# A change to a kernel

A Trainium2 kernel in raw Bass. Each change is traced through the code before it is run; then its result is given, and at the end why.

## The inputs

From the reference program:

~~~python
kernel_name = 'mk_adaln_d1_jaxref_r4_345ef3'
~~~

The reference program's inputs, by name, type and shape:

~~~text
L0_attn_x: float32 [16, 512, 256]
L0_attn_w_qkv: float32 [256, 768]
L0_attn_w_proj: float32 [256, 256]
L0_attn_b_proj: float32 [256]
L0_ffn_router_weight: float32 [16, 256]
L0_ffn_router_bias: float32 [16]
L0_ffn_w_gate: float32 [16, 128, 256]
L0_ffn_w_up: float32 [16, 128, 256]
L0_ffn_w_down: float32 [16, 256, 128]
L0_c: float32 [16, 256]
L0_wmod: float32 [256, 1536]
~~~

## The kernel

This version passes the check below. Parts that the changes do not touch are left out, as marked.

~~~python
from contextlib import ExitStack
import numpy as np
import concourse.bass as bass
from concourse import mybir
ALU = mybir.AluOpType
ACT = mybir.ActivationFunctionType
F32 = mybir.dt.float32
F32R = mybir.dt.float32r
BF16 = mybir.dt.bfloat16
AX_X = mybir.AxisListType.X
P = 128
BATCH, SEQ, DIM = 16, 512, 256
HEADS, HD = 16, 16
EXPERTS, INNER = 16, 128
GROUPS, TOP_GROUPS, TOP_K = 4, 2, 4
ROUTED_SCALE = 2.5
EPS = 1e-5
TILES = SEQ // P
KC = DIM // P
PAIRS = HEADS // 2
STRIP = 64
MROW = 48
OG = 4
SCALE = HD ** -0.5
NEG = -1e9
S_FILLS = 7
T_FILLS = 3
KT_AT = {0: 0, 1: SEQ, 3: SEQ + 3 * P, 2: 2 * SEQ}
PROBS = 2 * SEQ + 2 * P
ROUTER_STEPS = 36
EXPERT_W = 2 * KC * INNER + DIM
PRODUCTS = ((0, 0), (0, 1), (1, 0))
HALF = SEQ // 2
UNITS = 2 * EXPERTS
IN_TAIL = 12
class Signal:
    def __init__(self, sem, per):
        self.sem, self.per = sem, per
    def at(self, b, k):
        return b * self.per + k
def wait(eng, signal, b, k):
    value = signal.at(b, k)
    if isinstance(value, int) and value <= 0:
        return
    eng.wait_ge(signal.sem, value)
def wait_apart(eng, signal, b, k, passed):
    wait(eng, signal, b, k)
    eng.sem_inc(passed.sem, 1)
def build(nc, x, wqkv, wproj, bproj, rw, rbias, wex, ct, wmod, cosq, sinq, tril_bias, ident, pick, out):
    with ExitStack() as ctx:
        def sb(name, shape, dt=F32):
            return ctx.enter_context(nc.sbuf_tensor(name, shape, dt))
        def ps(name, shape):
            return ctx.enter_context(nc.psum_tensor(name, shape, F32))
        def signal(name, per):
            return Signal(ctx.enter_context(nc.semaphore(name)), per)
# ... lines 57 to 59 left out
        w_part = [sb(n, [P, EXPERTS, EXPERT_W], F32R) for n in ("w_high", "w_low")]
# ... lines 61 to 65 left out
        pick_r = sb("pick_r", [2 * EXPERTS, EXPERTS], F32R)
# ... lines 67 to 75 left out
        QT = sb("QT", [P, PAIRS, SEQ], F32R)
        KT = sb("KT", [P, PAIRS, SEQ], F32R)
        V = sb("V", [P, TILES, HEADS, HD + 1])
        probs = sb("probs", [P, 2, PROBS])
        OT = sb("OT", [P, HEADS // OG, SEQ])
# ... lines 81 to 86 left out
        mt = sb("mt", [P, TILES, P])
        cT = sb("cT", [2 * EXPERTS, SEQ], F32R)
        modA = sb("modA", [P, 4])
        modB = sb("modB", [P, 4])
# ... lines 91 to 95 left out
        before = sb("before", [P, TILES * GROUPS * GROUPS])
# ... lines 97 to 100 left out
        QS, KS = stacks[:, 0], stacks[:, 1]
# ... lines 102 to 105 left out
        R = work[:, :, :].rearrange("p s n -> p (s n)").rearrange("p (i n) -> p i n", i=16)
        w_mod = [flat[:, 0:6 * DIM], OT[:, :, :].rearrange("p g n -> p (g n)")[:, 0:6 * DIM]]
        c_sb, c_e, c_d, c_r, c_s = (flat[:, 6 * DIM + i * 32:6 * DIM + i * 32 + 32] for i in range(5))
        gfin = flat[0:BATCH, 6 * DIM + 160:9 * DIM + 160].rearrange("p (t n) -> p t n", t=3)
        g16, sg16 = work[0:BATCH, 0, :], work[0:BATCH, 1, :]
        b16 = o_tok[0:BATCH, 0, :]
        stage = [t[:, :, :].rearrange("p t d -> p (t d)")[:, 0:EXPERT_W] for t in (x1, x1_prev)]
        ps_s = ps("ps_s", [P, 2, SEQ])
        ps_t = ps("ps_t", [P, 2, SEQ])
        ps_o = ps("ps_o", [P, SEQ])
        ps_g = ps("ps_g", [P, SEQ])
        ps_y = ps("ps_y", [P, SEQ])
        ps_c = ps("ps_c", [P, SEQ])
        gate_dram = nc.dram_tensor("gate_dram", (BATCH, 3, DIM), F32).ap()
        weights_in = signal("weights_in", 0)
        consts_in = signal("consts_in", 0)
        mod_in = signal("mod_in", 0)
        expert_in = [signal(f"expert_in{i}", 0) for i in range(2)]
        w_high_done = signal("w_high_done", 0)
        w_low_done = signal("w_low_done", 0)
        setup_v = signal("setup_v", 0)
        o_cleared = signal("o_cleared", 0)
# ... lines 128 to 132 left out
        xres_loaded = signal("xres_loaded", 16)
        prev_copied = signal("prev_copied", 16)
        gates_loaded = signal("gates_loaded", 32)
        gateb_loaded = signal("gateb_loaded", 16)
        stored = signal("stored", 32)
        consts_set = signal("consts_set", 3)
        s_filled = signal("s_filled", PAIRS * S_FILLS)
        t_filled = signal("t_filled", HEADS * T_FILLS)
        pv_done = signal("pv_done", HEADS)
        g_done, u_done, c_done = (signal(n, UNITS) for n in ("g_done", "u_done", "c_done"))
        d_done = signal("d_done", UNITS)
        h1_tr = signal("h1_tr", KC)
        o_tr = signal("o_tr", TILES)
        qkv_done = signal("qkv_done", TILES)
        on_tr = signal("on_tr", 2)
        proj_done = signal("proj_done", 2)
        h2_tr = signal("h2_tr", KC)
        logits_done = signal("logits_done", 1)
        c_tr = signal("c_tr", 1)
        stack_tr = signal("stack_tr", 4 * TILES)
        exp_done = signal("exp_done", HEADS * T_FILLS)
        ot_ready = signal("ot_ready", HEADS // OG)
        tanh_done = signal("tanh_done", UNITS)
        a_high_done = signal("a_high_done", UNITS)
        a_low_done = signal("a_low_done", UNITS)
        h2_high = signal("h2_high", KC)
        h2_low = signal("h2_low", KC)
        h1_ready = signal("h1_ready", KC)
        rounded = signal("rounded", 2 * TILES)
        v_ready = signal("v_ready", TILES)
        on_ready = signal("on_ready", 2)
        stack_ready = signal("stack_ready", 4 * TILES)
        h2_ready = signal("h2_ready", KC)
        rexp_done = signal("rexp_done", 1)
        ct_ready = signal("ct_ready", 1)
        s_used = signal("s_used", PAIRS * S_FILLS)
        m_high = signal("m_high", PAIRS)
        m_ready = signal("m_ready", PAIRS)
        gt_done, gu_done, a_ready = (signal(n, UNITS) for n in ("gt_done", "gu_done", "a_ready"))
        ln1 = signal("ln1", 4)
        ln2 = signal("ln2", 4)
        mod_a = signal("mod_a", 1)
        mod_b = signal("mod_b", 1)
        linv = signal("linv", TILES)
        o_tok_ready = signal("o_tok_ready", TILES)
        roped = signal("roped", TILES)
        low_ready = signal("low_ready", TILES)
        ga_mul = signal("ga_mul", 2)
# ... lines 181 to 191 left out
        LAST = BATCH - 1
        def every_batch(eng, first, middle, last):
            first(0)
            with eng.Fori(1, LAST) as b:
                middle(b)
            last(LAST)
        block = ctx.enter_context(nc.Block())
        def after_pair(p):
            first = (5 * p + 1) // 2
            return list(range(first, (5 * p + 6) // 2))
        assert [u for p in range(PAIRS) for u in after_pair(p)] == list(range(UNITS - IN_TAIL))
        @block.sync
        def _(sp):
            def dram_x(b):
                return x[b].rearrange("(t p) d -> p t d", p=P)
            def gate_rows(b, lo, hi):
                src = gate_dram[b, lo:hi, :]
                return bass.AP(src.tensor, src.offset, [[0, P], [DIM, hi - lo], [1, DIM]]) if isinstance(b, int) \
                    else gate_dram[bass.ds(b, 1), lo:hi, :].broadcast_to([P, hi - lo, DIM])
            sp.dma_start(x_in[:], dram_x(0)).then_inc(x_loaded.sem, 16)
            sp.dma_start(c_sb, ct).then_inc(mod_in.sem, 16)
            for c in range(KC):
                sp.dma_start(w_mod[c], wmod[:, c, :]).then_inc(mod_in.sem, 16)
            sp.dma_start(b16, bproj.broadcast_to([BATCH, DIM])).then_inc(mod_in.sem, 16)
            sp.dma_start(idn[:], ident).then_inc(consts_in.sem, 16)
            sp.dma_start(cos_t[:], cosq).then_inc(consts_in.sem, 16)
            sp.dma_start(sin_t[:], sinq).then_inc(consts_in.sem, 16)
            sp.dma_start(mask[:], tril_bias).then_inc(consts_in.sem, 16)
            sp.dma_start(pick_f[:], pick).then_inc(consts_in.sem, 16)
            sp.dma_start(rb[:], rbias.broadcast_to([P, EXPERTS])).then_inc(consts_in.sem, 16)
            sp.dma_start(w_qkv[:], wqkv).then_inc(weights_in.sem, 16)
            sp.dma_start(w_proj[:], wproj).then_inc(weights_in.sem, 16)
# ... lines 224 to 233 left out
            def set_aside(b):
                wait(sp, x1_ready, b, 2)
                wait(sp, ln2, b, 4)
                wait(sp, stored, b - 1, 32)
                sp.dma_start(x1_prev[:], x1[:]).then_inc(prev_copied.sem, 16)
                wait(sp, y_ready, b - 1, 2)
                sp.dma_start(gate_b[:], gate_rows(b, 1, 2).rearrange("p o d -> p (o d)")).then_inc(gateb_loaded.sem, 16)
            def store(b):
                dst = out[b].rearrange("(t p) d -> p t d", p=P)
                for f in range(2):
                    wait(sp, out_ready, b, f + 1)
                    sp.dma_start(dst[:, 2 * f:2 * f + 2, :], x1_prev[:, 2 * f:2 * f + 2, :]).then_inc(stored.sem, 16)
# ... lines 246 to 262 left out
            store(LAST)
            sp.wait_ge(stored.sem, 32 * BATCH)
        @block.tensor
        def _(pe):
            mm = nc.tensor.matmul
            def fill_s(b, p, k):
                f = p * S_FILLS + k
                wait(pe, s_used, b, f - 1)
                bank = ps_s[:, f % 2, :]
                if k == S_FILLS - 1:
                    wait(pe, m_ready, b, p + 1)
                    for t in range(TILES):
                        ins = nc.tensor.transpose(bank[:, t * P:(t + 1) * P], mt[:, t, :], idn[:])
                else:
                    r0 = STRIP * (k // 3)
                    for qt, at, n in (((3, 0, SEQ),), ((2, 0, 3 * P),), ((0, 0, 2 * P), (1, 2 * P, 2 * P)))[k % 3]:
                        ins = mm(bank[:, at:at + n], QT[r0:r0 + MROW, p, qt * P:(qt + 1) * P],
                                 KT[r0:r0 + MROW, p, 0:n], start=True, stop=True)
                ins.then_inc(s_filled.sem, 1)
            def fill_t(b, h, k):
                f = h * T_FILLS + k
                if k == 0 and h % 2 == 0:
                    wait(pe, s_used, b, (h // 2 + 1) * S_FILLS)
                wait(pe, exp_done, b, f - 1)
                if f < 2:
                    wait(pe, ct_ready, b - 1, 1)
                bank = ps_t[:, f % 2, :]
                r0, p = STRIP * (h % 2), h // 2
                for kt, at, q0 in (((0, 0, 0),), ((3, 2 * P, 2 * P), (1, 0, P)), ((2, 0, 2 * P),))[k]:
                    ins = mm(bank[:, at:at + SEQ - q0], KT[r0:r0 + STRIP, p, kt * P:(kt + 1) * P],
                             QT[r0:r0 + STRIP, p, q0:SEQ], start=True, stop=True)
                ins.then_inc(t_filled.sem, 1)
            def values(b, h):
# ... lines 296 to 302 left out
                for kt in range(TILES):
                    n = SEQ - kt * P
                    ins = mm(ps_o[r0:r0 + HD + 1, kt * P:SEQ], V[:, kt, h, :], probs[:, h % 2, KT_AT[kt]:KT_AT[kt] + n],
                             start=kt == 0, stop=kt == TILES - 1)
                ins.then_inc(pv_done.sem, 1)
            def gate_or_up(b, u, which):
                e, t0 = u % EXPERTS, HALF * (u // EXPERTS)
                n = 0
                for c in range(KC):
                    w0 = (KC * which + c) * INNER
                    for a, x_ in PRODUCTS:
                        n += 1
                        ins = mm(ps_g[:, which * HALF:(which + 1) * HALF], w_part[a][:, e, w0:w0 + INNER],
                                 h2_part[x_][:, c, t0:t0 + HALF], start=n == 1, stop=n == KC * len(PRODUCTS))
                ins.then_inc((g_done, u_done)[which].sem, 1)
            def gate(b, u):
                if u == 0:
                    wait(pe, h2_low, b, KC)
                wait(pe, gu_done, b, u)
                gate_or_up(b, u, 0)
            def up(b, u):
                wait(pe, tanh_done, b, u + 1)
                wait(pe, gt_done, b, u + 1)
                gate_or_up(b, u, 1)
            def weight(b, u):
                if u == 0:
                    wait(pe, ct_ready, b, 1)
                wait(pe, a_ready, b, u)
                t0 = HALF * (u // EXPERTS)
                mm(ps_c[:, 0:HALF], pick_r[:, u % EXPERTS:u % EXPERTS + 1].broadcast_to([2 * EXPERTS, P]),
                   cT[:, t0:t0 + HALF], start=True, stop=True).then_inc(c_done.sem, 1)
            def down(b, u):
                e = u % EXPERTS
                wait(pe, a_low_done, b, u + 1)
                if e == 0:
                    if u:
                        wait(pe, y_ready, b, 1)
                    else:
                        wait(pe, y_ready, b - 1, 2)
                for t in range(2):
                    for n, (a, w) in enumerate(PRODUCTS):
                        ins = mm(ps_y[:, t * DIM:(t + 1) * DIM], a_part[a][:, u % 2, t * P:(t + 1) * P],
                                 w_part[w][:, e, 2 * KC * INNER:EXPERT_W], start=e == 0 and t == 0 and n == 0,
                                 stop=e == EXPERTS - 1 and n == len(PRODUCTS) - 1, skip_group_check=True)
                ins.then_inc(d_done.sem, 1)
            def unit(b, u):
                gate(b, u)
                up(b, u)
                weight(b, u)
                if u:
                    down(b, u - 1)
            def attention(b, moe):
                m = b - 1
                wait(pe, stack_ready, b, 4 * TILES)
                for k in range(S_FILLS):
                    fill_s(b, 0, k)
                for p in range(PAIRS):
                    h0, h1, more = 2 * p, 2 * p + 1, p + 1 < PAIRS
                    u = after_pair(p)
                    if more:
                        fill_s(b, p + 1, 0)
                    fill_t(b, h0, 0)
                    if moe:
                        gate(m, u[0])
                    if more:
                        fill_s(b, p + 1, 1)
                    fill_t(b, h0, 1)
                    if moe:
                        up(m, u[0])
                    if more:
                        fill_s(b, p + 1, 2)
                    fill_t(b, h0, 2)
                    if more:
                        fill_s(b, p + 1, 3)
                    if moe:
                        weight(m, u[0])
                        if u[0]:
                            down(m, u[0] - 1)
                    if more:
                        fill_s(b, p + 1, 4)
                    if p:
                        values(b, h0 - 1)
                    if more:
                        fill_s(b, p + 1, 5)
                    fill_t(b, h1, 0)
                    if moe:
                        gate(m, u[1])
                    fill_t(b, h1, 1)
                    if moe:
                        up(m, u[1])
                    fill_t(b, h1, 2)
                    if moe:
                        weight(m, u[1])
                        down(m, u[1] - 1)
                    if more:
                        fill_s(b, p + 1, 6)
                    values(b, h0)
                    if moe:
                        for v in u[2:]:
                            unit(m, v)
                values(b, HEADS - 1)
            def h1_transposes(b):
                wait(pe, ln1, b, 4)
                for c in range(KC):
                    bank = ps_s[:, c, :]
                    for t in range(TILES):
                        ins = nc.tensor.transpose(bank[:, t * P:(t + 1) * P], x_in[:, t, c * P:(c + 1) * P], idn[:])
                    ins.then_inc(h1_tr.sem, 1)
            def qkv(b, t):
                if t == 0:
                    wait(pe, h1_ready, b, KC)
                wait(pe, roped, b, t)
                wait(pe, v_ready, b, t)
                hT = [h1T[:, c, t * P:(t + 1) * P] for c in range(KC)]
                for c in range(KC):
                    mm(ps_s[:, 0, :], hT[c], w_qkv[:, c, 0:2 * DIM], start=c == 0, stop=c == KC - 1)
                at = (t % 2) * DIM
                for c in range(KC):
                    ins = mm(ps_s[:, 1, at:at + DIM], hT[c], w_qkv[:, c, 2 * DIM:3 * DIM], start=c == 0, stop=c == KC - 1)
                ins.then_inc(qkv_done.sem, 1)
            def stack(b, t):
# ... lines 424 to 437 left out
            def o_transposes(b, t):
                if t == 0:
                    wait(pe, ot_ready, b, HEADS // OG)
                if t:
                    wait(pe, o_tok_ready, b, t)
                for g in range(HEADS // OG):
                    ins = nc.tensor.transpose(ps_o[:, g * P:(g + 1) * P], OT[:, g, t * P:(t + 1) * P], idn[:])
                ins.then_inc(o_tr.sem, 1)
            def on_transposes(b, f):
                wait(pe, o_tok_ready, b, TILES)
                if f:
                    wait(pe, x1_ready, b, 1)
                for t in (2 * f, 2 * f + 1):
                    for c in range(KC):
                        at = (t % 2) * DIM + c * P
                        ins = nc.tensor.transpose(ps_o[:, at:at + P], o_tok[:, t, c * P:(c + 1) * P], idn[:])
                    if t % 2:
                        ins.then_inc(on_tr.sem, 1)
            def project(b, f):
                wait(pe, on_ready, b, f + 1)
                for t in (2 * f, 2 * f + 1):
                    for c in range(KC):
                        ins = mm(ps_o[:, (t % 2) * DIM:(t % 2 + 1) * DIM], onT[:, c, t * P:(t + 1) * P],
                                 w_proj[:, c, :], start=c == 0, stop=c == KC - 1)
                ins.then_inc(proj_done.sem, 1)
            def h2_transposes(b, c):
                if c == 0:
                    wait(pe, ln2, b, 4)
                wait(pe, h2_ready, b, c)
                for t in range(TILES):
                    ins = nc.tensor.transpose(ps_o[:, t * P:(t + 1) * P], x_in[:, t, c * P:(c + 1) * P], idn[:])
                ins.then_inc(h2_tr.sem, 1)
            def logits(b):
                wait(pe, h2_ready, b, KC)
                for t in range(TILES):
                    for c in range(KC):
                        ins = mm(ps_o[:, t * EXPERTS:(t + 1) * EXPERTS], h2T[:, c, t * P:(t + 1) * P],
                                 w_router[:, c, :], start=c == 0, stop=c == KC - 1)
                ins.then_inc(logits_done.sem, 1)
            def weight_transposes(b):
                wait(pe, router, b, ROUTER_STEPS)
                for t in range(TILES):
                    ins = nc.tensor.transpose(ps_o[0:2 * EXPERTS, t * P:(t + 1) * P], cs[:, t, :], idn[:])
                ins.then_inc(c_tr.sem, 1)
            def tail(b, moe, more):
                n, m = b + 1, b - 1
                def units(*us):
                    if moe:
                        for u in us:
                            unit(m, UNITS - IN_TAIL + u)
# ... lines 488 to 522 left out
                if moe:
                    down(m, UNITS - 1)
                h2_transposes(b, 0)
                if more:
                    stack(n, 3)
                h2_transposes(b, 1)
                logits(b)
                weight_transposes(b)
            pe.wait_ge(mod_in.sem, 64)
            pe.wait_ge(setup_v.sem, 3)
            scT = c_s.rearrange("p (c b) -> p c b", c=KC)
            for i, (a, col) in enumerate([(1, 0), (1, 1), (0, 0), (0, 1), (4, 0), (4, 1), (3, 0), (3, 1)]):
                for c in range(KC):
                    ins = mm(ps_c[:, i * BATCH:(i + 1) * BATCH], w_mod[c][:, a * DIM + col * P:a * DIM + (col + 1) * P],
                             scT[:, c, :], start=c == 0, stop=c == KC - 1)
            ins.then_inc(setup_t.sem, 1)
            pe.wait_ge(o_cleared.sem, 1)
            for i, a in enumerate((2, 5)):
                for c in range(KC):
                    ins = mm(ps_o[0:BATCH, i * DIM:(i + 1) * DIM], scT[:, c, :], w_mod[c][:, a * DIM:(a + 1) * DIM],
                             start=c == 0, stop=c == KC - 1)
            ins.then_inc(setup_t.sem, 1)
            pe.wait_ge(consts_in.sem, 96)
# ... lines 546 to 551 left out
            def batch(b, moe, more):
                attention(b, moe)
                tail(b, moe, more)
            every_batch(pe, lambda b: batch(b, False, True), lambda b: batch(b, True, True),
                        lambda b: batch(b, True, False))
            for u in range(UNITS):
                unit(LAST, u)
            down(LAST, UNITS - 1)
        @block.scalar
        def _(ac):
            def copy(dst, src):
                return nc.scalar.activation(dst, src, ACT.Copy)
            def exps(b, h, k):
                f = h * T_FILLS + k
                wait(ac, t_filled, b, f + 1)
                if k == 0:
                    wait(ac, pv_done, b, h - 1)
                at, n = ((0, SEQ), (SEQ, SEQ), (2 * SEQ, 2 * P))[k]
                nc.scalar.activation(probs[:, h % 2, at:at + n], ps_t[:, f % 2, 0:n], ACT.Exp, scale=SCALE)\
                    .then_inc(exp_done.sem, 1)
            def high(b, u):
                wait(ac, a_ready, b, u + 1)
                if u >= 2:
                    wait(ac, d_done, b, u - 1)
                else:
                    wait(ac, d_done, b - 1, UNITS)
                copy(a_part[0][:, u % 2, :], act[:, u % 2, :]).then_inc(a_high_done.sem, 1)
            def tanh(b, u):
                wait(ac, g_done, b, u + 1)
                if u >= 2:
                    wait(ac, a_low_done, b, u - 1)
                else:
                    wait(ac, a_low_done, b - 1, UNITS)
                nc.scalar.activation(act[:, u % 2, :], ps_g[:, 0:HALF], ACT.Tanh, scale=0.5).then_inc(tanh_done.sem, 1)
            def unit(b, u):
                if u:
                    high(b, u - 1)
                tanh(b, u)
            def o_out(b, g):
                wait(ac, pv_done, b, OG * (g + 1))
                wait(ac, stack_tr, b, 4 * TILES)
                copy(OT[:, g, :], ps_o[:]).then_inc(ot_ready.sem, 1)
            def attention(b, moe):
                m = b - 1
                for p in range(PAIRS):
                    u = after_pair(p)
                    exps(b, 2 * p, 0)
                    if moe:
                        unit(m, u[0])
                    exps(b, 2 * p, 1)
                    exps(b, 2 * p, 2)
                    if p and (2 * p - 1) % OG == OG - 1:
                        o_out(b, (2 * p - 1) // OG)
                    exps(b, 2 * p + 1, 0)
                    if moe:
                        unit(m, u[1])
                    exps(b, 2 * p + 1, 1)
                    exps(b, 2 * p + 1, 2)
                    if moe:
                        for v in u[2:]:
                            unit(m, v)
                o_out(b, HEADS // OG - 1)
            def h1_out(b):
                wait(ac, mod_a, b, 1)
                wait(ac, pv_done, b - 1, HEADS)
                for c in range(KC):
                    wait(ac, h1_tr, b, c + 1)
                    nc.scalar.activation(h1T[:, c, :], ps_s[:, c, :], ACT.Identity,
                                         scale=modA[:, c:c + 1], bias=modA[:, 2 + c:3 + c]).then_inc(h1_ready.sem, 1)
            def v_out(b, t):
                wait(ac, qkv_done, b, t + 1)
                wait(ac, pv_done, b - 1, HEADS)
                copy(V[:, t, :, 0:HD], ps_s[:, 1, (t % 2) * DIM:(t % 2 + 1) * DIM].rearrange("p (h d) -> p h d", d=HD))\
                    .then_inc(v_ready.sem, 1)
            def round_qk(b, t):
                wait(ac, rope_sum, b, t + 1)
                wait(ac, stack_tr, b, 4 * t)
                if t == 0:
                    wait(ac, o_tr, b - 1, TILES)
                src = work[:, 0, :].rearrange("p (s h d) -> p s h d", s=2, d=HD)
                for i, (dst, step) in enumerate(((QS, 2), (KS, 1))):
                    view = dst[:, :, 0:MROW].rearrange("p h (s d) -> p s h d", d=HD)[:, 0:step + 1:step]
                    nc.scalar.activation(view.bitcast(F32R), src[:, i:i + 1].broadcast_to([P, 2, HEADS, HD]), ACT.Copy)\
                        .then_inc(rounded.sem, 1)
            def stack_out(b, t):
                for k in range(4):
                    f = 4 * t + k
                    wait(ac, stack_tr, b, f + 1)
                    if t == 0 and k == 0:
                        wait(ac, t_filled, b - 1, HEADS * T_FILLS)
                    dst = (QT, KT)[k // 2][:, 4 * (k % 2):4 * (k % 2) + 4, t * P:(t + 1) * P]
                    copy(dst, ps_t[:, f % 2, :].rearrange("p (j n) -> p j n", j=4)).then_inc(stack_ready.sem, 1)
            def on_out(b, f):
                wait(ac, on_tr, b, f + 1)
                src = ps_o[:].rearrange("p (t c n) -> p c t n", t=2, c=KC)
                dst = onT[:, :, 2 * f * P:(2 * f + 2) * P].rearrange("p c (t n) -> p c t n", t=2)
                copy(dst, src).then_inc(on_ready.sem, 1)
            def h2_out(b, c):
                if c == 0:
                    wait(ac, mod_b, b, 1)
                    if not (isinstance(b, int) and b == LAST):
                        wait(ac, qkv_done, b + 1, TILES)
                    wait(ac, u_done, b - 1, UNITS)
                wait(ac, h2_tr, b, c + 1)
                nc.scalar.activation(h2T[:, c, :], ps_o[:], ACT.Identity,
                                     scale=modB[:, c:c + 1], bias=modB[:, 2 + c:3 + c]).then_inc(h2_ready.sem, 1)
                wait(ac, h2_ready, b, c + 1)
                copy(h2_part[0][:, c, :], h2T[:, c, :]).then_inc(h2_high.sem, 1)
            def tail(b, moe, more):
                n, m = b + 1, b - 1
                def units(*us):
                    if moe:
                        for u in us:
                            unit(m, UNITS - IN_TAIL + u)
# ... lines 666 to 696 left out
                if moe:
                    high(m, UNITS - 1)
                h2_out(b, 0)
                if more:
                    stack_out(n, 3)
                h2_out(b, 1)
                wait(ac, logits_done, b, 1)
                nc.scalar.activation(R[:, 0, :], ps_o[:, 0:TILES * EXPERTS], ACT.Exp, scale=-1.0)\
                    .then_inc(rexp_done.sem, 1)
                wait(ac, c_tr, b, 1)
                wait(ac, c_done, b - 1, UNITS)
                copy(cT[:], ps_o[0:2 * EXPERTS, :]).then_inc(ct_ready.sem, 1)
            ac.wait_ge(mod_in.sem, 64)
            nc.scalar.activation(c_e, c_sb, ACT.Exp, scale=-1.0).then_inc(setup_a.sem, 1)
            ac.wait_ge(setup_p.sem, 5)
            ac.wait_ge(gates_out.sem, 16)
            h1_out(0)
            for t in range(TILES):
                v_out(0, t)
                round_qk(0, t)
                stack_out(0, t)
            for e in range(EXPERTS):
                ac.wait_ge(expert_in[e % 2].sem, 16 * (e // 2 + 1))
                copy(w_part[0][:, e, :], stage[e % 2]).then_inc(w_high_done.sem, 1)
            def batch(b, moe, more):
                attention(b, moe)
                tail(b, moe, more)
            every_batch(ac, lambda b: batch(b, False, True), lambda b: batch(b, True, True),
                        lambda b: batch(b, True, False))
            for u in range(UNITS):
                unit(LAST, u)
            high(LAST, UNITS - 1)
        @block.vector
        def _(ve):
            tt, ts, stt = nc.vector.tensor_tensor, nc.vector.tensor_scalar, nc.vector.scalar_tensor_tensor
            def row_max(b, p, k):
                f = p * S_FILLS + k
                wait_apart(ve, s_filled, b, f + 1, ve_passed)
                h = 2 * p + k // 3
                for qt, at in (((3, 0),), ((2, 0),), ((0, 0), (1, 2 * P)))[k % 3]:
                    n = (qt + 1) * P
                    ins = nc.vector.tensor_tensor_reduce(
                        out=ps_s[:, f % 2, at:at + n], in0=ps_s[:, f % 2, at:at + n], in1=mask[:, SEQ - n:SEQ], scale=1.0,
                        scalar=-3.0e38, op0=ALU.add, op1=ALU.max, accum_out=mmax[:, h, qt:qt + 1])
                ins.then_inc(s_used.sem, 1)
            def maxima(b, p):
                wait(ve, s_used, b, p * S_FILLS + 6)
                wait(ve, s_filled, b, p * S_FILLS)
                src = mmax[:, 2 * p:2 * p + 2, :]
                dst = mt[:, :, :].rearrange("p t (h r) -> p h t r", h=2)
                high, low = dst[:, :, :, MROW:MROW + 1], dst[:, :, :, MROW + 1:MROW + 2]
                src = src.unsqueeze(3)
                ts(high.bitcast(F32R), src, -1.0, None, ALU.mult).then_inc(m_high.sem, 1)
                wait(ve, m_high, b, p + 1)
                stt(out=low.bitcast(F32R).rearrange("p h t o -> p h (t o)"), in0=src.rearrange("p h t o -> p h (t o)"),
                    scalar=-1.0, in1=high.rearrange("p h t o -> p h (t o)"), op0=ALU.mult, op1=ALU.subtract)\
                    .then_inc(m_ready.sem, 1)
            def maxima_in(b, p):
                f = p * S_FILLS + S_FILLS - 1
                wait(ve, s_filled, b, f + 1)
                tt(QT[:, p, :], ps_s[:, f % 2, :], QT[:, p, :].bitcast(F32), ALU.add).then_inc(s_used.sem, 1)
            def gate_tanh(b, u):
                wait(ve, tanh_done, b, u + 1)
                buf = act[:, u % 2, :]
                stt(out=buf, in0=buf, scalar=1.0, in1=ps_g[:, 0:HALF], op0=ALU.add, op1=ALU.mult)\
                    .then_inc(gt_done.sem, 1)
            def gate_up(b, u):
                wait(ve, u_done, b, u + 1)
                wait(ve, gt_done, b, u + 1)
                buf = act[:, u % 2, :]
                tt(buf, buf, ps_g[:, HALF:SEQ], ALU.mult).then_inc(gu_done.sem, 1)
            def weigh(b, u):
                wait(ve, c_done, b, u + 1)
                wait(ve, gu_done, b, u + 1)
                buf = act[:, u % 2, :]
                tt(buf, buf, ps_c[:, 0:HALF], ALU.mult).then_inc(a_ready.sem, 1)
                if u % EXPERTS == 0 and u:
                    scaled(b, 0)
            def unit(b, u):
                gate_tanh(b, u)
                gate_up(b, u)
                weigh(b, u)
            def scaled(b, f):
                wait(ve, d_done, b, EXPERTS * (f + 1))
                if f == 0:
                    wait(ve, gateb_loaded, b, 16)
                    wait(ve, out_ready, b - 1, 2)
                else:
                    wait(ve, out_ready, b, 1)
                tt(y_sb[:, :].rearrange("p (t d) -> p t d", t=2), ps_y[:].rearrange("p (t d) -> p t d", t=2),
                   gate_b[:, :].unsqueeze(1).broadcast_to([P, 2, DIM]), ALU.mult).then_inc(y_ready.sem, 1)
            def norm(b, src, dst, sig, rs, first):
                if first:
                    for t in range(TILES):
                        ins = nc.vector.bn_stats(stats[:, t, :], src[:, t, :])
                    ins.then_inc(sig.sem, 1)
                    wait_apart(ve, sig, b, 1, ve_passed)
# ... lines 794 to 798 left out
                else:
                    wait(ve, rs, b, 1)
                    for t in range(TILES):
                        ins = ts(dst[:, t, :], src[:, t, :], mv[:, t, 0:1], rstd[:, t:t + 1], ALU.subtract, ALU.mult)
                    ins.then_inc(sig.sem, 1)
            def norm1(b, first):
                if first:
                    wait(ve, x_loaded, b, 16)
                    wait(ve, rstd2, b - 2, 1)
                norm(b, x_in, x_in, ln1, rstd1, first)
            def attention(b, moe, more):
                m = b - 1
                def reds(*ks):
                    if p + 1 < PAIRS:
                        for k in ks:
                            row_max(b, p + 1, k)
                for k in range(S_FILLS - 1):
                    row_max(b, 0, k)
                maxima(b, 0)
                maxima_in(b, 0)
                for p in range(PAIRS):
                    u = after_pair(p)
                    reds(0, 1)
                    if moe:
                        gate_tanh(m, u[0])
                    reds(2, 3)
                    if moe:
                        gate_up(m, u[0])
                    reds(4)
                    if moe:
                        weigh(m, u[0])
                    reds(5)
                    if p + 1 < PAIRS:
                        maxima(b, p + 1)
                    if moe:
                        gate_tanh(m, u[1])
                        gate_up(m, u[1])
                        weigh(m, u[1])
                    if p + 1 < PAIRS:
                        maxima_in(b, p + 1)
                    if moe:
                        for v in u[2:]:
                            unit(m, v)
                    if more and p == 2:
                        norm1(b + 1, True)
                    if more and p == 4:
                        norm1(b + 1, False)
                    if more and p == 5:
                        wait(ve, h1_ready, b, KC)
                        nc.vector.tensor_copy(modA[:], mods_of(b + 1, 0)).then_inc(mod_a.sem, 1)
                    if p == 5:
                        wait(ve, h2_ready, b - 1, KC)
                        nc.vector.tensor_copy(modB[:], mods_of(b, 4)).then_inc(mod_b.sem, 1)
            def mods_of(b, lo):
                if isinstance(b, int):
                    return mods[:, b, lo:lo + 4]
                return mods[:, bass.ds(b, 1), lo:lo + 4].rearrange("p o n -> p (o n)")
            def o_token(b, t):
                wait(ve, o_tr, b, t + 1)
                wait(ve, on_tr, b - 1, 2)
                src = ps_o[:].rearrange("p (h r) -> p h r", r=32)
                nc.vector.reciprocal(lin[:, t % 2, :].unsqueeze(2), src[:, :, HD:HD + 1]).then_inc(linv.sem, 1)
                wait(ve, linv, b, t + 1)
                tt(o_tok[:, t, :].rearrange("p (h d) -> p h d", d=HD), src[:, :, 0:HD],
                   lin[:, t % 2, :].unsqueeze(2).broadcast_to([P, HEADS, HD]), ALU.mult).then_inc(o_tok_ready.sem, 1)
            def rope(b, t):
                wait(ve, qkv_done, b, t + 1)
                wait(ve, low_ready, b, t)
                wait(ve, rounded, b, 2 * t)
                wait(ve, rope_sum, b, t)
                src = ps_s[:, 0, :].rearrange("p (h s d) -> p h s d", s=2, d=HD // 2)
                c = work[:, 1, :].rearrange("p (h s d) -> p h s d", s=2, d=HD // 2)
                full = [P, 2 * HEADS, 2, HD // 2]
                tt(work[:, 0, :].rearrange("p (g d) -> p g d", d=HD // 2),
                   ps_s[:, 0, :].rearrange("p (g d) -> p g d", d=HD // 2),
                   cos_t[:, t:t + 1, :].broadcast_to([P, 4 * HEADS, HD // 2]), ALU.mult)
                tt(c, src[:, :, ::-1, :], sin_t[:, t:t + 1, :, :].broadcast_to(full), ALU.mult).then_inc(roped.sem, 1)
            def low_qk(b, t):
                wait(ve, rounded, b, 2 * t + 2)
                src = work[:, 0, :].rearrange("p (s h d) -> p s h d", s=2, d=HD)
                tt(QS[:, :, HD:2 * HD].bitcast(F32R), src[:, 0], QS[:, :, 0:HD], ALU.subtract)
                tt(KS[:, :, 2 * HD:3 * HD].bitcast(F32R), src[:, 1], KS[:, :, 0:HD], ALU.subtract)\
                    .then_inc(low_ready.sem, 1)
            def residual(b, f):
# ... lines 883 to 886 left out
                t1 = y_sb[:, :].rearrange("p (t d) -> p t d", t=2)
                tt(view, view, gates[:, 1:2, :].broadcast_to([P, 2, DIM]), ALU.add).then_inc(xg_add.sem, 1)
                wait(ve, proj_done, b, f + 1)
                wait(ve, x1_ready, b, f)
                wait(ve, out_ready, b - 1, 1)
                tt(t1, ps_o[:].rearrange("p (t d) -> p t d", t=2), gates[:, 0:1, :].broadcast_to([P, 2, DIM]),
                   ALU.mult).then_inc(ga_mul.sem, 1)
                wait(ve, ga_mul, b, f + 1)
                wait(ve, xg_add, b, f + 1)
                tt(view, view, t1, ALU.add).then_inc(x1_ready.sem, 1)
            def h2_rest(b, c):
                wait(ve, h2_high, b, c + 1)
                tt(h2_part[1][:, c, :], h2T[:, c, :], h2_part[0][:, c, :].bitcast(F32), ALU.subtract)\
                    .then_inc(h2_low.sem, 1)
            def route(b):
                k = [0]
                def step(ins, then=wait):
                    k[0] += 1
                    ins.then_inc(router.sem, 1)
                    then(ve, router, b, k[0])
                G = GROUPS
# ... lines 908 to 968 left out
            def tail(b, moe, more):
                n, m = b + 1, b - 1
                def units(*us):
                    if moe:
                        for u in us:
                            unit(m, UNITS - IN_TAIL + u)
# ... lines 975 to 994 left out
                wait(ve, x1_ready, b, 2)
                norm(b, x1, x_in, ln2, rstd2, True)
                if more:
                    rope(n, 2)
# ... lines 999 to 1013 left out
                route(b)
            nc.vector.memset(ps_o[:], 0.0).then_inc(o_cleared.sem, 1)
            ve.wait_ge(setup_a.sem, 1)
            ts(c_d, c_e, 1.0, None, ALU.add).then_inc(setup_v.sem, 1)
            ve.wait_ge(setup_v.sem, 1)
            nc.vector.reciprocal(c_r, c_d).then_inc(setup_v.sem, 1)
            ve.wait_ge(setup_v.sem, 2)
            tt(c_s, c_r, c_sb, ALU.mult).then_inc(setup_v.sem, 1)
            ve.wait_ge(setup_t.sem, 1)
            src = ps_c[:, 0:8 * BATCH].rearrange("p (i b) -> p b i", i=8)
            for i, add in enumerate((1.0, 0.0, 1.0, 0.0)):
                ins = ts(mods[:, :, 2 * i:2 * i + 2], src[:, :, 2 * i:2 * i + 2], add, None, ALU.add)
            ins.then_inc(setup_v.sem, 1)
            ve.wait_ge(setup_t.sem, 2)
            ts(g16, ps_o[0:BATCH, :], 0.0, 2.0, ALU.is_ge, ALU.mult).then_inc(setup_v.sem, 1)
            ve.wait_ge(setup_v.sem, 5)
            ts(g16, g16, -1.0, None, ALU.add).then_inc(setup_v.sem, 1)
            ts(sg16, ps_o[0:BATCH, :], -1.0, None, ALU.mult).then_inc(setup_v.sem, 1)
            ve.wait_ge(setup_v.sem, 7)
            stt(out=sg16, in0=sg16, scalar=0.25, in1=ps_o[0:BATCH, :], op0=ALU.max, op1=ALU.max).then_inc(setup_v.sem, 1)
            ve.wait_ge(setup_v.sem, 8)
            tt(gfin[:, 0:2, :].rearrange("p t n -> p (t n)"), g16, sg16, ALU.mult).then_inc(setup_v.sem, 1)
            ve.wait_ge(setup_v.sem, 9)
            tt(gfin[:, 2, :], gfin[:, 0, :], b16, ALU.mult).then_inc(setup_v.sem, 1)
            ve.wait_ge(consts_in.sem, 96)
            ve.wait_ge(setup_v.sem, 10)
            nc.vector.tensor_copy(pick_r[:], pick_f[:]).then_inc(setup_v.sem, 1)
            nc.vector.memset(pfx[:], 0.0).then_inc(setup_v.sem, 1)
            ve.wait_ge(setup_v.sem, 12)
            ve.wait_ge(setup_p.sem, 5)
            norm1(0, True)
            norm1(0, False)
            nc.vector.tensor_copy(modA[:], mods[:, 0, 0:4]).then_inc(mod_a.sem, 1)
# ... lines 1047 to 1049 left out
            for e in range(EXPERTS):
                ve.wait_ge(w_high_done.sem, e + 1)
                tt(w_part[1][:, e, :], stage[e % 2], w_part[0][:, e, :].bitcast(F32), ALU.subtract)\
                    .then_inc(w_low_done.sem, 1)
            def batch(b, moe, more):
                attention(b, moe, more)
                tail(b, moe, more)
            every_batch(ve, lambda b: batch(b, False, True), lambda b: batch(b, True, True),
                        lambda b: batch(b, True, False))
            for u in range(UNITS):
# ... lines 1060 to 1063 left out
            def mask_probs(b, h):
                wait_apart(po, exp_done, b, T_FILLS * (h + 1), po_passed)
                buf = probs[:, h % 2, :]
                a = bass.AP(buf.tensor, buf.offset, [buf.ap[0], [SEQ, 3], [1, P]])
                po.affine_select(out=a, in_=a, compare_op=ALU.is_ge, fill=0.0, base=0,
                                 pattern=[[0, 3], [1, P]], channel_multiplier=-1).then_inc(masked.sem, 1)
                d = probs[:, h % 2, KT_AT[3]:KT_AT[3] + P]
                po.affine_select(out=d, in_=d, compare_op=ALU.is_ge, fill=0.0, base=0,
                                 pattern=[[1, P]], channel_multiplier=-1).then_inc(masked.sem, 1)
            def rope_add(b, t):
                wait(po, roped, b, t + 1)
                po.tensor_tensor(work[:, 0, :], work[:, 0, :], work[:, 1, :], ALU.add).then_inc(rope_sum.sem, 1)
            def inv_std(b, sig, rs):
                wait(po, sig, b, 3)
                po.tensor_tensor(rstd[:], vare[:], half[:], ALU.pow).then_inc(rs.sem, 1)
            def low(b, u):
                wait(po, a_high_done, b, u + 1)
                po.tensor_tensor(a_part[1][:, u % 2, :], act[:, u % 2, :], a_part[0][:, u % 2, :].bitcast(F32),
                                 ALU.subtract).then_inc(a_low_done.sem, 1)
                if u == EXPERTS:
                    add_stream(b, 0)
            def add_stream(b, f):
                if f == 0:
                    wait(po, prev_copied, b, 16)
                wait(po, y_ready, b, f + 1)
                x_ = x1_prev[:, 2 * f:2 * f + 2, :].rearrange("p t d -> p (t d)")
                po.tensor_tensor(x_, x_, y_sb[:], ALU.add).then_inc(out_ready.sem, 1)
            def stack_constants(b):
                wait_apart(po, o_tr, b - 1, TILES, po_passed)
                po.memset(QS[:, :, MROW:STRIP], 0.0).then_inc(consts_set.sem, 1)
                po.memset(KS[:, :, MROW:MROW + 2], 1.0).then_inc(consts_set.sem, 1)
                po.memset(KS[:, :, MROW + 2:STRIP], 0.0).then_inc(consts_set.sem, 1)
            def attention(b, moe, more):
                m = b - 1
                for p in range(PAIRS):
                    u = after_pair(p)
                    if moe and u[0]:
                        low(m, u[0] - 1)
                    mask_probs(b, 2 * p)
                    if moe:
                        low(m, u[1] - 1)
                    mask_probs(b, 2 * p + 1)
                    if moe:
                        for v in u[2:]:
                            low(m, v - 1)
                    if more and p == 3:
                        inv_std(b + 1, ln1, rstd1)
            def tail(b, moe, more):
                n, m = b + 1, b - 1
                def units(*us):
                    if moe:
                        for u in us:
                            low(m, UNITS - IN_TAIL + u - 1)
# ... lines 1117 to 1149 left out
            def batch(b, moe, more):
                attention(b, moe, more)
                tail(b, moe, more)
# ... lines 1153 to 1157 left out
def kernel(L0_attn_x, L0_attn_w_qkv, L0_attn_w_proj, L0_attn_b_proj, L0_ffn_router_weight, L0_ffn_router_bias,
# ... lines 1159 to 1161 left out
    def rows(w):
        w = np.asarray(w)
        return w.reshape(KC, P, w.shape[1]).transpose(1, 0, 2)
# ... lines 1165 to 1192 left out
    args = {n: nc.dram_tensor(n, a.shape, mybir.dt.from_np(a.dtype), kind="ExternalInput").ap() for n, a in arrays.items()}
    y = nc.dram_tensor("y", (BATCH, SEQ, DIM), F32, kind="ExternalOutput").ap()
# ... lines 1195 to 1198 left out
~~~

## The check

Each version is built for the chip and then run in the instruction-level simulator with its race detector on. The run must end, and the outputs must be finite and agree with the reference within bounds. A version can fail by a data race, a semaphore race, a deadlock, NaN or inf, wrong values, a read of memory that it has not written, or a refusal by the build. The simulator fills memory that was never written with NaN and refuses most reads of bytes that still belong to an earlier tile.

## Change 1, to the kernel above

~~~diff
--- before.py
+++ after.py
@@ -115,7 +115,7 @@
         ps_o = ps("ps_o", [P, SEQ])
         ps_g = ps("ps_g", [P, SEQ])
         ps_y = ps("ps_y", [P, SEQ])
-        ps_c = ps("ps_c", [P, SEQ])
+        ps_u = ps("ps_u", [P, SEQ])
         gate_dram = nc.dram_tensor("gate_dram", (BATCH, 3, DIM), F32).ap()
         weights_in = signal("weights_in", 0)
         consts_in = signal("consts_in", 0)
@@ -168,7 +168,7 @@
         s_used = signal("s_used", PAIRS * S_FILLS)
         m_high = signal("m_high", PAIRS)
         m_ready = signal("m_ready", PAIRS)
-        gt_done, gu_done, a_ready = (signal(n, UNITS) for n in ("gt_done", "gu_done", "a_ready"))
+        gt_done, gw_done, a_ready = (signal(n, UNITS) for n in ("gt_done", "gw_done", "a_ready"))
         ln1 = signal("ln1", 4)
         ln2 = signal("ln2", 4)
         mod_a = signal("mod_a", 1)
@@ -312,24 +312,23 @@
                     w0 = (KC * which + c) * INNER
                     for a, x_ in PRODUCTS:
                         n += 1
-                        ins = mm(ps_g[:, which * HALF:(which + 1) * HALF], w_part[a][:, e, w0:w0 + INNER],
+                        ins = mm((ps_g, ps_u)[which][:, 0:HALF], w_part[a][:, e, w0:w0 + INNER],
                                  h2_part[x_][:, c, t0:t0 + HALF], start=n == 1, stop=n == KC * len(PRODUCTS))
                 ins.then_inc((g_done, u_done)[which].sem, 1)
             def gate(b, u):
                 if u == 0:
                     wait(pe, h2_low, b, KC)
-                wait(pe, gu_done, b, u)
+                wait(pe, gw_done, b, u)
                 gate_or_up(b, u, 0)
+                weight(b, u)
             def up(b, u):
-                wait(pe, tanh_done, b, u + 1)
-                wait(pe, gt_done, b, u + 1)
+                wait(pe, a_ready, b, u)
                 gate_or_up(b, u, 1)
             def weight(b, u):
                 if u == 0:
                     wait(pe, ct_ready, b, 1)
-                wait(pe, a_ready, b, u)
                 t0 = HALF * (u // EXPERTS)
-                mm(ps_c[:, 0:HALF], pick_r[:, u % EXPERTS:u % EXPERTS + 1].broadcast_to([2 * EXPERTS, P]),
+                mm(ps_g[:, HALF:SEQ], pick_r[:, u % EXPERTS:u % EXPERTS + 1].broadcast_to([2 * EXPERTS, P]),
                    cT[:, t0:t0 + HALF], start=True, stop=True).then_inc(c_done.sem, 1)
             def down(b, u):
                 e = u % EXPERTS
@@ -348,7 +347,6 @@
             def unit(b, u):
                 gate(b, u)
                 up(b, u)
-                weight(b, u)
                 if u:
                     down(b, u - 1)
             def attention(b, moe):
@@ -375,7 +373,6 @@
                     if more:
                         fill_s(b, p + 1, 3)
                     if moe:
-                        weight(m, u[0])
                         if u[0]:
                             down(m, u[0] - 1)
                     if more:
@@ -392,7 +389,6 @@
                         up(m, u[1])
                     fill_t(b, h1, 2)
                     if moe:
-                        weight(m, u[1])
                         down(m, u[1] - 1)
                     if more:
                         fill_s(b, p + 1, 6)
@@ -533,7 +529,7 @@
             scT = c_s.rearrange("p (c b) -> p c b", c=KC)
             for i, (a, col) in enumerate([(1, 0), (1, 1), (0, 0), (0, 1), (4, 0), (4, 1), (3, 0), (3, 1)]):
                 for c in range(KC):
-                    ins = mm(ps_c[:, i * BATCH:(i + 1) * BATCH], w_mod[c][:, a * DIM + col * P:a * DIM + (col + 1) * P],
+                    ins = mm(ps_u[:, i * BATCH:(i + 1) * BATCH], w_mod[c][:, a * DIM + col * P:a * DIM + (col + 1) * P],
                              scT[:, c, :], start=c == 0, stop=c == KC - 1)
             ins.then_inc(setup_t.sem, 1)
             pe.wait_ge(o_cleared.sem, 1)
@@ -760,22 +756,22 @@
                 buf = act[:, u % 2, :]
                 stt(out=buf, in0=buf, scalar=1.0, in1=ps_g[:, 0:HALF], op0=ALU.add, op1=ALU.mult)\
                     .then_inc(gt_done.sem, 1)
+            def weigh(b, u):
+                wait(ve, c_done, b, u + 1)
+                wait(ve, gt_done, b, u + 1)
+                buf = act[:, u % 2, :]
+                tt(buf, buf, ps_g[:, HALF:SEQ], ALU.mult).then_inc(gw_done.sem, 1)
             def gate_up(b, u):
                 wait(ve, u_done, b, u + 1)
-                wait(ve, gt_done, b, u + 1)
+                wait(ve, gw_done, b, u + 1)
                 buf = act[:, u % 2, :]
-                tt(buf, buf, ps_g[:, HALF:SEQ], ALU.mult).then_inc(gu_done.sem, 1)
-            def weigh(b, u):
-                wait(ve, c_done, b, u + 1)
-                wait(ve, gu_done, b, u + 1)
-                buf = act[:, u % 2, :]
-                tt(buf, buf, ps_c[:, 0:HALF], ALU.mult).then_inc(a_ready.sem, 1)
+                tt(buf, buf, ps_u[:, 0:HALF], ALU.mult).then_inc(a_ready.sem, 1)
                 if u % EXPERTS == 0 and u:
                     scaled(b, 0)
             def unit(b, u):
                 gate_tanh(b, u)
+                weigh(b, u)
                 gate_up(b, u)
-                weigh(b, u)
             def scaled(b, f):
                 wait(ve, d_done, b, EXPERTS * (f + 1))
                 if f == 0:
@@ -823,17 +819,17 @@
                         gate_tanh(m, u[0])
                     reds(2, 3)
                     if moe:
+                        weigh(m, u[0])
+                    reds(4)
+                    if moe:
                         gate_up(m, u[0])
-                    reds(4)
-                    if moe:
-                        weigh(m, u[0])
                     reds(5)
                     if p + 1 < PAIRS:
                         maxima(b, p + 1)
                     if moe:
                         gate_tanh(m, u[1])
+                        weigh(m, u[1])
                         gate_up(m, u[1])
-                        weigh(m, u[1])
                     if p + 1 < PAIRS:
                         maxima_in(b, p + 1)
                     if moe:
@@ -1020,7 +1016,7 @@
             ve.wait_ge(setup_v.sem, 2)
             tt(c_s, c_r, c_sb, ALU.mult).then_inc(setup_v.sem, 1)
             ve.wait_ge(setup_t.sem, 1)
-            src = ps_c[:, 0:8 * BATCH].rearrange("p (i b) -> p b i", i=8)
+            src = ps_u[:, 0:8 * BATCH].rearrange("p (i b) -> p b i", i=8)
             for i, add in enumerate((1.0, 0.0, 1.0, 0.0)):
                 ins = ts(mods[:, :, 2 * i:2 * i + 2], src[:, :, 2 * i:2 * i + 2], add, None, ALU.add)
             ins.then_inc(setup_v.sem, 1)
~~~

### Trace

1. The diff, in order.
- PSUM allocation: `ps_c` becomes `ps_u`, same shape [P, SEQ], one 2 KiB bank.
- Semaphores: `gu_done` becomes `gw_done`, still UNITS per batch.
- `gate_or_up`: gate writes `ps_g[:, 0:HALF]` as before. Up moves from `ps_g[:, HALF:SEQ]` to `ps_u[:, 0:HALF]`.
- `gate`: waits on `gw_done` and now ends by calling `weight(b, u)`.
- `up`: the waits on `tanh_done` and `gt_done` go; one on `a_ready` at u comes in.
- `weight`: its `a_ready` wait goes; its output moves from `ps_c` to `ps_g[:, HALF:SEQ]`.
- `unit` and `attention` on TensorE: the separate `weight` calls go.
- Setup: the modulation product and its read move from `ps_c` to `ps_u`.
- VectorE: `weigh` now precedes `gate_up`; it reads `ps_g[:, HALF:SEQ]` and increments `gw_done`. `gate_up` reads `ps_u`, increments `a_ready` and calls `scaled`.

2. Allocation and names. `ps_s` and `ps_t` take two banks each, and `ps_o`, `ps_g`, `ps_y`, `ps_u` one each, which is eight banks as before. `ps_u` holds 8*16 = 128 columns in setup and 256 later, out of 512. The printed uses of `ps_c` and `gu_done` are all renamed. The operands remain a TensorE output in PSUM and a VectorE instruction with a single PSUM input, which is legal.

3. Setup and first use of `ps_u`. TensorE writes it and increments `setup_t`; VectorE waits for `setup_t` 1, then reads. Before unit 0 runs its `up`, TensorE has passed `gate(0, 0)`, which waits for `h2_low` and, through `weight`, for `ct_ready`. Those come from VectorE and ScalarE work after `mods` was filled, so the setup read is finished. This place closes.

4. Does `up` overwrite `ps_u` before it is read? `up(b, u)` waits for `a_ready` at 32b + u. For u = 0 that is the previous batch's last `gate_up`; for u = 7 it is seven units of the batch; for u = 31 it is thirty-one. `gate_up` is the only unit-time reader of `ps_u`, and its increment is attached to the reading `tt`. The bank therefore has one owner at a time.

5. Does `gate` overwrite `ps_g` too early? `gate(b, u)` waits for `gw_done` at 32b + u. `weigh(u-1)` waits for `gt_done` at u, and `gate_tanh(u-1)` waits for `tanh_done` at u. All three readers of unit u-1 are thus behind that wait, so reuse across units holds for u = 1, 16 and 31 alike.

6. Is there a cycle in the new order? Take pair p with units u0 and u1. TensorE does gate and weight of u0, `fill_s` 1, `fill_t`, up of u0, then `fill_s` 2. VectorE does `reds(0, 1)`, `gate_tanh`, `reds(2, 3)`, `weigh`, `reds(4)`, `gate_up`, `reds(5)`. `weigh` needs `c_done`, already issued with the gate; `gate_up` needs `u_done`, issued before `fill_s` 2; `reds(4)` needs fill 4, whose own wait is for `row_max` 2. Nothing points backwards. For p = 6, `after_pair` gives 15, 16, 17. `gate_up(16)` calls `scaled`, which waits for `d_done` 16, from `down(m, 15)`; that follows `up(m, 16)` and a `fill_t` waiting only for `exp_done`. No deadlock shows here.

7. The `act` buffer. ScalarE writes tanh; VectorE adds one and multiplies by the gate, multiplies by the routing weight, then by up. Each waits for the one before through `tanh_done`, `gt_done` or `gw_done`, and `high` waits for `a_ready`. The product is only reordered.

8. Does `weight` inside `gate` meet another access of the `ps_g` bank? The gate's last matmul ends with `ins.then_inc((g_done, u_done)[which].sem, 1)`. The next TensorE instruction is the `weight` matmul into `ps_g[:, HALF:SEQ]`. For u = 0 it waits for `ct_ready`; for every other u nothing remains in front of it.
ScalarE's `tanh` has `wait(ac, g_done, b, u + 1)` and an `a_low_done` wait, then reads `ps_g[:, 0:HALF]`. It does not wait for `c_done`, and `weight` does not wait for `tanh_done`.
At b = 0, u = 1: `g_done` reaches 2, ScalarE may start the tanh, and TensorE starts the weight write. Both cover 128 partitions of one 2 KiB bank, in columns 0 to 255 and 256 to 511.

9. Do disjoint columns excuse that? The Trainium skill's PSUM page says they do not: two different engines on one bank and quadrant at once collide, disjoint columns included, and the hardware does not arbitrate. Its rule is to guard by bank and quadrant, not by address.
In the earlier version `up` wrote this same second half only after `tanh_done` and `gt_done` at u + 1. The diff deletes both waits, and the new writer of that half receives neither.

10. Could another wait order the pair indirectly? For `weight(u)` to follow `tanh(u)`, TensorE would have to see a signal from after that tanh. Before the matmul it sees only `gw_done` at u, which concerns unit u-1. For `tanh(u)` to follow `weight(u)`, ScalarE would need `c_done` of this unit; its only printed `c_done` wait is for a finished batch, before `cT` is copied. `a_low_done` concerns earlier units. The pair is unordered in every unit.

11. VectorE's `gate_tanh` also reads `ps_g[:, 0:HALF]` before `weigh` has waited for `c_done`. Its `tanh_done` wait does not put it after the weight matmul, so this is a second unordered pair on the bank.

12. Accumulation bits: the weight matmul's `start=True` clears bits over the bank, but the gate group is complete and its data stay. The gate values are not lost this way.

13. Weighing. Buffer reuse, data flow and progress hold up. The fault met first is the TensorE weight write against ScalarE's tanh read of the same bank, released by the same gate completion and therefore likely to overlap directly. The forecast is a PSUM bank conflict, reported as a data race in the first batch of expert units.

Verdict before the run: it fails with a data race (chance of passing: 6 in 100).

### Result

The version failed with a data race.

~~~text
PsumBankConflict: PSUM bank conflict (core 0): Activation READ(ps_g) and the earlier PE WRITE(ps_g) both use PSUM bank 5, partitions 0-31, and nothing orders them: the earlier instruction is PE instruction #493 and engine Activation is only synchronized with PE instructions through #492.
Prior Instruction I-1009 :  PE Matmult wait:S[ct_ready]>=R[PE_PE_every_batch_fori_930_i_snap_933] out=[dt.float32@ps_g_set+256:[[512, 128], [1, 256]]] in=[dt.float32r@cT_set:[[512, 32], [1, 256]], dt.float32r@pick_r_set:[[16, 32], [0, 128]]] start_tensor_calc=True stop_tensor_calc=True tile_size=(32, 128) tile_position=(0, 0)  update:S[c_done]++1
Current Instruction I-4848 : ACT Activation wait:S[a_low_done]>=R[Activation_tmp_4845] out=[dt.float32@act_set:[[512, 128], [1, 256]]] in=[dt.float32@ps_g_set:[[512, 128], [1, 256]], 0, 0.5, 0] func=ActivationFunctionType.Tanh  update:S[tanh_done]++1
~~~

## Trying a fix

Steps 8 to 10 found this: PE #493, the `weight` matmul at `ps_g_set+256`, is unordered with the Activation `Tanh` read, synchronized only through #492. Issuing `weight` before the gate matmuls places it behind `g_done`; this also covers step 11's `gate_tanh` pair without a new wait.

~~~diff
--- before.py
+++ after.py
@@ -320,6 +320,6 @@
                     wait(pe, h2_low, b, KC)
                 wait(pe, gw_done, b, u)
+                weight(b, u)
                 gate_or_up(b, u, 0)
-                weight(b, u)
             def up(b, u):
                 wait(pe, a_ready, b, u)
~~~

Both writes now follow `gw_done` and precede the `g_done` increment, so the tanh and `gate_tanh` reads come after both. The gate's `start=True` clears bits but leaves the finished weight data. For u = 0 the `ct_ready` wait moves ahead of the gate, but its producers need no gate of that batch. No wait is added. Left-out tail code and a race hidden behind the first remain the risks; a pass is likely. Chance of passing: 86 in 100.

The patched version passed the check.

The pass confirms that no unordered access to the `ps_g` bank is left for the check to find, and that the earlier `ct_ready` wait deadlocks nothing, left-out tail included; it was not run on a chip. The patch cures the fault. It gives up the weight write beside the tanh, which was the fault, and, in unit 0 of the last batch, gate matmuls before `ct_ready`. In `attention` the gate of unit 0 already comes after `fill_t(b, 0, 0)`, which waits for the `ct_ready` of that batch of units, so nothing is given up there. No other printed place needs mending.

## Why change 1 failed

The rule that decides is the Trainium skill's on PSUM: two engines must not use one bank and quadrant together, whatever the columns. Before the change, `up` wrote the second half only after `tanh_done` and `gt_done` at u + 1, and the weight product had its own bank, `ps_c`. By the same skill, such a collision on a chip raises an error and corrupts reads; not run here.

The trace in hindsight. The forecast was right. Steps 8 and 9 decided it.

Step 10 is false in "it sees only `gw_done` at u". For u = 0 the queue has also passed `h2_low` and `ct_ready`, and the message prints `ct_ready` on the weight matmul; in `attention`, `exp_done` waits precede it too. None of these follows the tanh of that unit, so the conclusion stands. The step is also too narrow in "ScalarE would need `c_done` of this unit": any increment that TensorE raises on that weight matmul or on a later matmul would do. ScalarE waits for none of those in the printed lines before that tanh, so the pair stays unordered.

The result settles the tanh pair. Step 11 is too broad in its second pair, `gate_tanh` against the weight write. In `attention`, for `u[0]` with p + 1 < PAIRS, `reds(0, 1)` has already waited for the `s_filled` of `fill_s(b, p + 1, 1)`, which TensorE issues after that weight matmul, so the pair is ordered there. For `u[1]` and the units after it no printed wait orders the pair; the message does not name it. The patched version orders it everywhere, since `gate_tanh` follows `tanh_done` and so `g_done`. No register value is printed for step 13's "first batch".

To carry over. When a matmul output moves into a PSUM bank and quadrant that another engine accesses, check each such access, even where the columns are disjoint. It is ordered if it waits, directly or through another engine's increment, for an increment raised by that matmul or a later one on the queue, or if the matmul waits in the same way for an increment raised by the access or a later compute instruction of its engine.
